# A change to a kernel

A Trainium2 kernel in raw Bass. Each change is traced through the code before it is run; then its result is given, and at the end why.

## The inputs

From the reference program:

~~~python
kernel_name = 'mk_recurrent_d1_jaxref_r8_5a8500'
~~~

The reference program's inputs, by name, type and shape:

~~~text
L0_attn_x: float32 [16, 512, 128]
L0_attn_time_maa_k: float32 [128]
L0_attn_time_maa_v: float32 [128]
L0_attn_time_maa_r: float32 [128]
L0_attn_time_decay: float32 [16]
L0_attn_time_faaaa: float32 [16]
L0_attn_Wr: float32 [128, 128]
L0_attn_br: float32 [128]
L0_attn_Wk: float32 [128, 128]
L0_attn_bk: float32 [128]
L0_attn_Wv: float32 [128, 128]
L0_attn_bv: float32 [128]
L0_attn_Wo: float32 [128, 128]
L0_attn_bo: float32 [128]
L0_ffn_gate_W: float32 [8, 128]
L0_ffn_w1_e: float32 [8, 128, 512]
L0_ffn_w3_e: float32 [8, 128, 512]
L0_ffn_w2_e: float32 [8, 512, 128]
L0_ffn_w1_s: float32 [8, 128, 64]
L0_ffn_w3_s: float32 [8, 128, 64]
L0_ffn_w2_s: float32 [8, 64, 128]
~~~

## The kernel

This version passes the check below. Parts that the changes do not touch are left out, as marked.

~~~python
import itertools
from contextlib import ExitStack
import numpy as np
import concourse.bass as bass
from concourse import mybir
F32, F16, I32 = mybir.dt.float32, mybir.dt.float16, mybir.dt.int32
ALU = mybir.AluOpType
ACT = mybir.ActivationFunctionType
AX = mybir.AxisListType.X
P = 128
HEADS, HD = 16, 8
Q = 64
CH = P // Q
GROUP = 32
GROUPS = P // GROUP
HPG = GROUP // HD
HALF = 64
SEQ = 512
TPS = SEQ // P
# ... lines 20 to 25 left out
SW = 2.0 ** 8
SY = 2.0 ** 6
CONST = {}
def constants(routed):
    p = np.arange(P)
    j, i = p % Q, np.arange(Q)
    parts = {
        "ident": np.eye(P),
        "not_before": -(p[:, None] >= p[None, :]).astype(np.float32),
        "head": (p[:, None] % HALF // HD == np.arange(HALF)[None, :] // HD) / (SW * SW),
        "first2": np.repeat(p[:, None] < 2, P, 1),
        "slot_y": ((p[:, None] // HD) % HPG == np.arange(HPG)[None, :]) * (SY / SW),
        "slot": (p[:, None] // HD) % HPG == np.arange(HPG)[None, :],
        "gap": np.maximum(i[None, :] - j[:, None] - 1, 0),
        "later": (i[None, :] > j[:, None]) / (SW * SW),
        "same": (i[None, :] == j[:, None]) / (SW * SW),
        "step": np.repeat(i[None, :], P, 0),
        "left": np.repeat(Q - 1 - i[None, :], P, 0),
# ... lines 44 to 51 left out
    at, out = 0, []
# ... lines 53 to 58 left out
def build(nc, nb, x, decay, per_head, maa, wT, bias, bias_rows, gateT, w1e, w3e, w2e, w1s, w3s, w2s, const, out):
# ... lines 60 to 66 left out
    NG = nb // 4
    NA = TPS * NG
# ... lines 69 to 71 left out
    r_rows, rd_rows, k_rows, kd_rows = [nc.dram_tensor(f"{name}_rows", (NA, P, 512), F32, kind="Internal").ap()
# ... lines 73 to 75 left out
    with ctx:
        def sb(name, shape, dt=F32):
            return ctx.enter_context(nc.sbuf_tensor(name, shape, dt))
        def carve(*regions):
            left = [[r, 0] for r in regions]
            def take(shape, dt=F32):
                n = int(np.prod(shape[1:]))
                words = n if dt != F16 else n // 2
                for r in left:
                    if r[1] + words <= r[0].shape[1]:
                        v = r[0][:, r[1]:r[1] + words]
                        r[1] += words
                        break
                else:
                    raise ValueError("no room")
                if dt != F32:
                    v = v.bitcast(dt)
                names = "abcde"[:len(shape) - 1]
                if len(names) > 1:
                    v = v.rearrange(f"p ({' '.join(names)}) -> p {' '.join(names)}", **dict(zip(names, shape[1:])))
                return v
# ... lines 97 to 101 left out
        sem = Semaphores()
# ... lines 103 to 107 left out
        xh = sb("xh", [P, nb * XS], F16)
        xl = sb("xl", [P, nb * XS], F16)
        wwords = sb("wwords", [P, (EXPERTS + 1) * EW])
        FREE_EXPERTS = 3
        wh = wwords[:, 0:wwords.shape[1] // 2].bitcast(F16)
        wl = wwords[:, wwords.shape[1] // 2:].bitcast(F16)
        stage = sb("stage", [P, 2, EW])
        ffn = sb("ffn", [P, NT, P])
        not_before = sb("not_before", [P, P], F16)
        ones16 = sb("ones16", [P, P], F16)
        take = carve(ffn[:, 0:NT // 2, :].rearrange("p a b -> p (a b)"))
# ... lines 119 to 124 left out
        gateh = sb("gateh", [P, EXPERTS], F16)
        gatel = sb("gatel", [P, EXPERTS], F16)
# ... lines 127 to 131 left out
        sx = sb("sx", [P, 2, RING, UNIT], F16)
        sxh, sxl = [sx[:, i, :, :] for i in range(2)]
        hidden = sb("hidden", [P, 8 * 2 * UNIT])
        take = carve(hidden[:, :])
        sg = take([P, 2, 2 * UNIT])
        gu = take([P, 2, 2 * UNIT])
        guh = take([P, 4, WIDE], F16)
        gul = take([P, 4, WIDE], F16)
# ... lines 140 to 143 left out
        take = carve(ffn[:, NT // 2:, :].rearrange("p a b -> p (a b)"))
# ... lines 145 to 148 left out
        chosen = take([P, NT, EXPERTS], F16)
# ... lines 150 to 158 left out
        take = carve(sx[:, :, :, :].rearrange("p a b c -> p (a b c)").bitcast(F32))
        block_i, lane_i = [take([P, NT, 2]).bitcast(I32) for i in range(2)]
        block16, lane16 = [take([P, SETS, LANES, 2], F16) for i in range(2)]
        count16 = take([P, NBLK], F16)
# ... lines 163 to 165 left out
        take = carve(ybuf[:, :, :, :].rearrange("p a b c -> p (a b c)"))
        base = take([P, 3, NBLK])
        early = carve(wwords[:, FREE_EXPERTS * EW // 2:EXPERTS * EW // 2])
        late = carve(rows[:, :, :].rearrange("p a b -> p (a b)"))
        hot_lane = late([P, LANE_SETS, LANES, P], F16)
        hot_block = late([P, BLOCK_SETS, LANES, NBLK], F16)
        posf = late([P, NT, 2])
        found = late([P, NBLK])
        signed = late([P, NBLK])
        full, room, most, own, rest, start, gap = [late([P, EXPERTS]) for i in range(7)]
        wide_to, narrow_to = [late([P, EXPERTS + 1]) for i in range(2)]
        over = late([P, EXPERTS, max(FULLS, RESTS)])
        eun = late([P, WIDES + NARROWS, EXPERTS - 1])
        eidf = sb("eidf", [P, WIDES + NARROWS])
        eid = sb("eid", [P, WIDES + NARROWS], I32)
        dec = sb("dec", [P, 1])
        hdc = sb("hdc", [P, 2 * HEADS])
        rate = sb("rate", [P, 1])
        nrate = sb("nrate", [P, 1])
        rates = sb("rates", [P, HEADS])
        wmat = sb("wmat", [P, HEADS, Q])
        wtmp = early([P, HEADS, Q])
        same = late([P, HEADS, Q])
        w32r = early([P, P])
        ws32r = early([P, 2, P])
        wk = sb("wk", [P, Q])
        wb = sb("wb", [P, Q])
        ws = sb("ws", [P, 1])
# ... lines 194 to 202 stand in the diff
        brh = late([P, 3 * P], F16)
        brl = late([P, 3 * P], F16)
        brw = sb("brw", [P, 3 * P], F16)
        f2 = sb("f2", [P, P], F16)
        f2y = sb("f2y", [P, P], F16)
        minus_one = f2
        take = carve(rows[:, :, :].rearrange("p a b -> p (a b)"))
        k32 = take([P, KRING, 512])
        take = carve(rows[:, KRING * 4:(KRING * 4 + 20), :].rearrange("p a b -> p (a b)"))
        rbuf = take([P, 2, WIDE])
        dbuf = take([P, 2, WIDE])
        ypair = take([P, 2, TPU, P])
        def ring_of(q):
            return (ybuf, ypair)[q % RING // 2][:, q % 2, :, :]
        def ring_pair(q):
            return (ybuf, ypair)[q % RING // 2][:, :, :, :]
        take = carve(stage[:, :, :].rearrange("p a b -> p (a b)"), wwords[:, :], hidden[:, :],
                     rows[:, NT // 4:, :].rearrange("p a b -> p (a b)"))
        first_state = take([P, NG, 4 * HALF])
        r32 = take([P, RRING, 512])
        rd32 = take([P, KRING, 512])
        kd32 = take([P, KRING, 512])
        rm = take([P, 2, HPG, 512])
        kv32 = take([P, 2, 4, 2, P])
        kt32, v32 = [kv32[:, :, :, i, :] for i in range(2)]
# ... lines 228 to 235 stand in the diff
        xin = take([P, 2, 4, P])
        res = take([P, 2, 512])
        x_rows = x.rearrange("b (t p) d -> b p t d", p=P)
        x_unit = x.rearrange("(g b) (t p) d -> g t p b d", b=4, p=P)
        moe_unit = [rows_out[k * NTOK:(k + 1) * NTOK, :].rearrange("(g b t p) d -> g t p b d", b=4, t=TPS, p=P)
                    for k in range(2)]
        out_unit = out.rearrange("(g b) (t p) d -> g t p b d", b=4, p=P)
        block = ctx.enter_context(nc.Block())
        V, A, T, G = nc.vector, nc.scalar, nc.tensor, nc.gpsimd
        def rep(ap, n):
            return ap.unsqueeze(2).to_broadcast([ap.shape[0], ap.shape[1], n])
        def rep_mid(ap, n):
            return ap.unsqueeze(1).to_broadcast([ap.shape[0], n, ap.shape[1]])
        def expert_of(k):
            return (k - 1) % (EXPERTS + 1)
        MIXED = 4
        FIRST = SHARED - MIXED
        EARLY_NARROWS = 2
        sorted_units = [("narrow", i) for i in range(EARLY_NARROWS)] + [("wide", i) for i in range(WIDES)]
# ... lines 255 to 280 left out
            return i + 1 == NS or first_step(i + 1)
        def flips_at(i):
            v, j = steps[i]
            todo = blocks_of.get(v + 1, [])
            at = j - (2 if wide(v) else 0) if len(todo) == 1 else j // 2 if wide(v) and j % 2 == 0 else -1 if wide(v) else j
            return [todo[at]] if 0 <= at < len(todo) else []
        def where(u):
            return u // NG, u % NG
        def of_step(j):
            u, c = divmod(j, 2)
            return u, c, u % NG
        def last_step(j):
            u, c, _ = of_step(j)
            return j - 1 if c else 2 * (u - NG) + 1
        def tile(u, b):
            tt, g = where(u)
            return (4 * g + b) * TPS + tt
        def of_unit(u, a):
            tt, g = where(u)
            v = a[:, 4 * g * TPS:4 * (g + 1) * TPS]
# ... lines 301 to 308 stand in the diff
            return range(i * NHOTS // HOT_SLOTS, (i + 1) * NHOTS // HOT_SLOTS) if 0 <= i < HOT_SLOTS else range(0)
        def hot_of(n):
            m, j = divmod(n, LANES)
            k, g = divmod(j, LANES // 2)
            return m, k, g
        def slot_of(n):
            return next(i for i in range(HOT_SLOTS) if n in hots(i))
        def set_half(m):
            return HOT_FIRST + slot_of(LANES * m)
        def block_sets(i):
            return [m for m in range(SETS) if set_half(m) == i]
        def pair(a):
            return a.rearrange("p (a b) -> p a b", b=2)
        def low_on_pool(i):
            return i < LOWS_FIRST or (i < HOT_FIRST + HOT_SLOTS + HOT_LAG and i % 2 == 0)
        def lows(i, on_pool):
            return sum(low_on_pool(j) == on_pool for j in range(i + 1))
        LOWS_FIRST = 12
# ... lines 327 to 333 left out
        NJ = 2 * NA
# ... lines 335 to 338 left out
        def splits_of(i):
            return [divmod(j + 3, 3) for j in range(3 * EXPERTS) if SPLIT_AT[j] == i]
        LATE_STEP = 72
        R_PARTS, PARTS = NA, 2 * NA
        PART_STEP = 75
        def part_at(i):
            n, r = divmod(i - PART_STEP, 4)
# ... lines 346 to 348 left out
        def last_half(a, p):
            return a[:, (NA - 1) % 2, 2 * p * P:2 * (p + 1) * P]
        def at(u):
            return 0 <= u < NA
# ... lines 353 to 359 left out
        def sync_program(e):
# ... lines 361 to 370 left out
            def sp_late():
                nc.sync.wait_ge(sem["normed_out"], 16 * nb)
                nc.sync.dma_start(w32[:], wT).then_inc(sem["late_in"], 16)
# ... lines 374 to 402 left out
            def sp_r(u):
# ... lines 404 to 406 left out
                if u >= RRING:
                    for q in range(0, HPG, 2):
# ... lines 409 to 450 left out
            def sp_end_last(p):
                tt, g = where(NA - 1)
# ... lines 453 to 485 left out
            for u in range(NA + 1):
                if u >= 1 and u + 2 < NA:
                    sp_rd(u + 2)
                if u + 2 < NA:
                    sp_moe(u + 2)
                if u + KRING < NA:
                    sp_kd(u + KRING)
                if u < NA:
                    sp_x(u)
                if 0 < u < NA:
                    sp_end(u - 1)
                if u == NA:
                    sp_end_last(0)
                    sp_end_last(1)
                if u + RRING < NA:
                    sp_r(u + RRING)
                if u + KRING < NA:
                    sp_k(u + KRING)
            for s in range(2):
                e.wait_ge(sem[f"stored{s}"], 16 * len(range(s, NA - 1, 2)))
            e.wait_ge(sem["stored_last"], 32)
        @block.gpsimd
        def pool_program(e):
            def pool_prologue():
                for t in (xh, xl):
                    for b in range(nb):
                        G.memset(t[:, b * XS:b * XS + 2], 0.0).then_inc(sem["zero_cols"], 1)
            def pool_gaps():
                G.wait_ge(sem["const_in"], 16)
                G.wait_ge(sem["rates"], 4)
                G.tensor_tensor(wtmp[:, :, :], rep(rates[:, :], Q), rep_mid(C("gap"), HEADS), ALU.mult).then_inc(sem["gaps"], 1)
            def pool_norm(b):
                G.wait_ge(sem["shift"], b + 1)
                for t in range(b * TPS + 1, (b + 1) * TPS):
                    G.tensor_scalar(rows[:, t, :], rows[:, t, :], rstd[:, t:t + 1], shift[:, t:t + 1],
                                    ALU.mult, ALU.add).then_inc(sem["normed_g"], 1)
            def pool_first_low(i):
                G.wait_ge(sem["gu_hi"], i + 1)
                G.tensor_tensor(gul[:, i % 4, :], gu[:, i % 2, :], guh[:, i % 4, :], ALU.subtract).then_inc(sem["gu_lo_first"], 1)
            def pool_sorted(q):
                if q == 0:
                    G.wait_ge(sem["normed_out"], 16 * nb)
                    G.wait_ge(sem["source"], 1)
                if q >= NXB:
                    G.wait_ge(sem["s_flipped"], q - NXB + 1)
                for t in range(TPU):
                    at = block_at[q] * TPU + t
                    G.indirect_dma_start(srows[:, q % NXB, t, :], None, rows_in,
                                         bass.IndirectOffsetOnAxis(source[:, at:at + 1], 0)
                                         ).then_inc(sem[f"s_in{q % NXB}"], 16)
            def pool_scatter(q):
                G.wait_ge(sem["y_out"], unit_of[q] + 1)
                if q == 0:
                    G.wait_ge(sem["dest"], 1)
                for t in range(TPU):
                    at = block_at[q] * TPU + t
                    G.indirect_dma_start(rows_out, bass.IndirectOffsetOnAxis(dest[:, at:at + 1], 0),
                                         ring_of(q)[:, t, :], None).then_inc(sem[f"y_stored{q % RING}"], 16)
            def pool_state0():
                G.wait_ge(sem["w_hi"], 3 * (EXPERTS + 1))
                G.wait_ge(sem["w_lo"], 3 * (EXPERTS + 1))
                G.memset(st[0], 0.0).then_inc(sem["ready"], 1)
            def pool_mask(j):
                u, c, g = of_step(j)
                if last_step(j) >= 0:
                    G.wait_ge(sem["state"], last_step(j) + 1)
                if j == 0:
                    G.wait_ge(sem["ready"], 1)
                    G.wait_ge(sem["down"], NU)
                    for i in range(2):
                        G.wait_ge(sem[f"part_stored{i}"], 32 * len(range(i, PARTS, 2)))
                if u >= 2:
                    G.wait_ge(sem["inter"], u - 1)
# ... lines 559 to 568 stand in the diff
                    G.wait_ge(sem["weighed0"], u + 1)
                    G.wait_ge(sem["weighed1"], u + 1)
                    G.tensor_tensor(p0, p0, picked[1][:, u % PRING, :, :], ALU.add).then_inc(sem["pair_added"], 1)
                else:
                    G.wait_ge(sem["pair_added"], u + 1)
                    if u == 0:
                        G.wait_ge(sem["y_out"], NU)
                    G.tensor_tensor(p0, p0, of_unit(u, ffn), ALU.add).then_inc(sem["moe"], 1)
            def pool_gate(u):
                s = u % 2
                G.wait_ge(sem["out_read"], u + 1)
                G.wait_ge(sem["moe_silu"], u + 1)
                G.tensor_tensor(res[:, s, :], res[:, s, :], picked[0][:, u % PRING, :, :].rearrange("p b d -> p (b d)"),
                                ALU.mult).then_inc(sem["gated_out"], 1)
            def pool_end(u):
                s = u % 2
                if u < NA - 2:
                    G.wait_ge(sem["gated_out"], u + 1)
                else:
                    G.wait_ge(sem["s_read"], 1)
                G.wait_ge(sem[f"x_again{s}"], 16 * (u // 2 + 1))
                G.tensor_tensor(res[:, s, :], res[:, s, :], xin[:, s, :, :].rearrange("p b d -> p (b d)"),
                                ALU.add).then_inc(sem["res"], 1)
            pool_prologue()
            pool_gaps()
            for b in range(nb):
                pool_norm(b)
            for i in range(FIRST_STEPS):
                if low_on_pool(i):
                    pool_first_low(i)
            for q in range(ROUTED + SCATTER_LAG):
                if q < ROUTED:
                    pool_sorted(q)
                if q >= SCATTER_LAG:
# ... lines 603 to 611 stand in the diff
                    pool_end(u - 2)
                if at(u):
                    pool_add(u, 0)
                    pool_add(u, 1)
                if at(u - 1) and u - 1 < NA - 2:
                    pool_gate(u - 1)
                if at(u + 1):
                    pool_mask(2 * (u + 1) + 1)
                if u - 1 in (NA - 3, NA - 2):
                    pool_end(u - 1)
        @block.scalar
        def act_program(e):
            def act_std(b):
                T4 = slice(b * TPS, (b + 1) * TPS)
                A.wait_ge(sem["mv"], (b + 1) * TPS)
                A.activation(std[:, T4], mv[:, T4, 1], ACT.Sqrt, bias=C("eps")).then_inc(sem["std"], 1)
            def act_flip(b):
                A.wait_ge(sem["flipped"], b + 1)
                A.copy(xh[:, b * XS + 2:(b + 1) * XS], psum[b % 4][:, :]).then_inc(sem["x_hi"], 1)
# ... lines 631 to 635 left out
            def act_rest(b):
                A.wait_ge(sem["x_rest"], b + 1)
                A.copy(xl[:, b * XS + 2:(b + 1) * XS], psum[b % 4][:, :]).then_inc(sem["x_lo"], 1)
# ... lines 639 to 641 left out
            def act_split_w(k, part):
# ... lines 643 to 649 left out
                A.mul(wh[:, e * EW + at:e * EW + at + WIDTH], stage[:, s, at:at + WIDTH], SW).then_inc(sem["w_hi"], 1)
            def act_route():
                A.wait_ge(sem["route"], ROUTE_CHOSEN)
                A.activation(ta[:, :, :], ta[:, :, :], ACT.Exp, scale=1.0 / SW).then_inc(sem["exps"], 1)
                A.activation(top[1][:, :], top[1][:, :], ACT.Exp, scale=1.0 / SW).then_inc(sem["exps"], 1)
            def act_sorted(q):
# ... lines 656 to 658 left out
                A.copy(sxh[:, q % RING, :], psum[6][:, q % 2 * UNIT:(q % 2 + 1) * UNIT]).then_inc(sem["s_hi"], 1)
            def act_up(i):
                A.wait_ge(sem["up"], i + 1)
                A.activation(sg[:, i % 2, :], psum[2 * (i % 2)][:, :], ACT.Silu, scale=1.0 / SW).then_inc(sem["silu"], 1)
            def act_split(i):
                A.wait_ge(sem["gated"], i + 1)
                A.copy(guh[:, i % 4, :], gu[:, i % 2, :]).then_inc(sem["gu_hi"], 1)
            def act_down(v):
# ... lines 667 to 671 left out
                if not routed(v):
                    s = index(v)
                    A.mul(ffn[:, s * TPS:(s + 1) * TPS, :].rearrange("p t d -> p (t d)"), src,
                          0.5 / 8 / SW / SW).then_inc(sem["y_out"], 1)
                else:
# ... lines 677 to 682 left out
                    if wide(v):
                        A.copy(ring_pair(q).rearrange("p b t d -> p (b t d)"), src).then_inc(sem["y_out"], 1)
                    else:
                        A.copy(ring_of(q).rearrange("p t d -> p (t d)"), src[:, 0:UNIT]).then_inc(sem["y_out"], 1)
# ... lines 687 to 704 left out
            def act_decays():
                A.wait_ge(sem["rates"], 5)
                A.wait_ge(sem["gaps"], 1)
                A.activation(wmat[:, :, :], wtmp[:, :, :], ACT.Exp, scale=-1.0).then_inc(sem["decays"], 1)
                A.activation(wk[:, :], C("left"), ACT.Exp, scale=nrate[:, :]).then_inc(sem["decays"], 1)
                A.activation(wb[:, :], C("step"), ACT.Exp, scale=nrate[:, :]).then_inc(sem["decays"], 1)
                A.activation(ws[:, :], rate[:, :], ACT.Exp, scale=-float(Q)).then_inc(sem["decays"], 1)
            def act_kv(u, i):
                A.wait_ge(sem["kv"], 2 * u + i + 1)
                if u >= 2 and i == 0:
                    A.wait_ge(sem["upd"], 2 * (u - 1))
                    A.wait_ge(sem["av"], 2 * (u - 1))
                A.copy(kv32[:, u % 2, 2 * i:2 * i + 2, :, :].rearrange("p s a c -> p (s a c)"), psum[0]).then_inc(sem["kv32"], 1)
            def act_inter(u):
                A.wait_ge(sem["inter"], u + 1)
                if u >= 2:
                    A.wait_ge(sem["ysel"], HPG * 2 * (u - 1))
                A.copy(yint[:, u % 2, :], psum[0]).then_inc(sem["yint"], 1)
            def act_mask(u, q):
                A.wait_ge(sem[f"r_in{u % RRING}"], 16 * (u // RRING + 1))
                if u == 0:
                    A.wait_ge(sem["down"], NU)
# ... lines 727 to 738 stand in the diff
                    A.wait_ge(sem["gates"], 2)
                for b in range(4):
                    at = tile(u, b)
                    i = A.mul(picked[k][:, u % PRING, b, :], picked[k][:, u % PRING, b, :], gates[k][:, at:at + 1])
                i.then_inc(sem[f"weighed{k}"], 1)
            def act_out(u):
                A.wait_ge(sem["s_out"], u + 1)
                if u >= 2:
                    A.wait_ge(sem[f"stored{u % 2}"], 16 * (u // 2))
                A.mul(res[:, u % 2, :], psum[1], 1.0 / SY / SW).then_inc(sem["out_read"], 1)
            def act_moe(u):
                A.wait_ge(sem["moe"], u + 1)
                p0 = picked[0][:, u % PRING, :, :]
                A.activation(p0, p0, ACT.Silu).then_inc(sem["moe_silu"], 1)
            act_rates()
            act_minus_one()
            act_decays()
            for b in range(nb + 4):
                if b < nb:
# ... lines 758 to 776 left out
                    filled = flips_at(i) or splits_of(i) or block_sets(i - 1)
                    if y is not None and not filled:
                        act_down(steps[y][0])
                    if part_at(i - 1) is not None:
                        act_part(part_at(i - 1))
                    act_split(i)
                    if y is not None and filled:
                        act_down(steps[y][0])
                else:
                    if y is not None:
                        act_down(steps[y][0])
                if i == 26:
                    act_route()
            for u in range(-2, NA + 3):
                if at(u - 1):
                    act_weigh(u - 1, 0)
                if at(u - 2) and u - 2 < NA - 2:
                    act_out(u - 2)
# ... lines 795 to 802 stand in the diff
                if at(u - 1):
                    act_moe(u - 1)
# ... lines 805 to 812 stand in the diff
        @block.vector
        def dve_program(e):
            def dve_prologue():
                V.wait_ge(sem["const_in"], 16)
                V.tensor_copy(not_before[:, :], C("not_before")).then_inc(sem["tri"], 1)
                V.tensor_copy(count16[:, :], C("count")[:, 0:NBLK]).then_inc(sem["counts16"], 1)
                V.memset(ones16[:, :], 1.0).then_inc(sem["tri"], 1)
                V.wait_ge(sem["gate_in"], 16)
                V.tensor_scalar(gate32[:, :], gate32[:, :], SW, None, ALU.mult).then_inc(sem["gate_s"], 1)
                V.wait_ge(sem["gate_s"], 1)
                V.tensor_copy(gateh[:, :], gate32[:, :]).then_inc(sem["gate_s"], 1)
                V.wait_ge(sem["gate_s"], 2)
                V.tensor_tensor(gatel[:, :], gate32[:, :], gateh[:, :], ALU.subtract).then_inc(sem["gate_s"], 1)
            def dve_rates():
                V.wait_ge(sem["rates"], 2)
                V.tensor_scalar(rate[:, :], rate[:, :], 200.0, None, ALU.min).then_inc(sem["rates"], 1)
                V.tensor_scalar(rates[:, :], rates[:, :], 200.0, None, ALU.min).then_inc(sem["rates"], 1)
                V.wait_ge(sem["rates"], 3)
                V.tensor_scalar(nrate[:, :], rate[:, :], -1.0, None, ALU.mult).then_inc(sem["rates"], 1)
            def dve_r_weights(step):
                if step == 0:
                    V.wait_ge(sem["mix_in"], 48)
                    V.tensor_scalar(omx[:, :], mx[:, :], -1.0, 1.0, ALU.mult, ALU.add).then_inc(sem["mixes"], 1)
                    V.tensor_scalar(brs[:, :], brk[:, :], SW, None, ALU.mult).then_inc(sem["mixes"], 1)
                    V.wait_ge(sem["mixes"], 2)
                    V.tensor_scalar(ws32r[:, 0, :], w32r[:, :], omx[:, 0:1], SW, ALU.mult, ALU.mult).then_inc(sem["mixes"], 1)
                    V.tensor_scalar(ws32r[:, 1, :], w32r[:, :], mx[:, 0:1], SW, ALU.mult, ALU.mult).then_inc(sem["mixes"], 1)
                if step == 1:
                    V.wait_ge(sem["mixes"], 4)
                    V.tensor_copy(wph[:, 0:4:3, :], ws32r[:, :, :]).then_inc(sem["mixes"], 1)
                    V.wait_ge(sem["mixes"], 5)
                    V.tensor_tensor(wpl[:, 0:4:3, :], ws32r[:, :, :], wph[:, 0:4:3, :], ALU.subtract).then_inc(sem["mixes"], 1)
                    V.wait_ge(sem["decays"], 4)
                    V.tensor_scalar(wb[:, :], wb[:, :], SY / SW, None, ALU.mult).then_inc(sem["mixes"], 1)
# ... lines 847 to 853 left out
            def dve_norm(b):
                T4 = slice(b * TPS, (b + 1) * TPS)
# ... lines 856 to 864 left out
            def dve_split_w(k, part):
# ... lines 866 to 870 left out
                V.scalar_tensor_tensor(wl[:, e * EW + at:e * EW + at + WIDTH], stage[:, s, at:at + WIDTH], SW,
                                            wh[:, e * EW + at:e * EW + at + WIDTH], ALU.mult, ALU.subtract).then_inc(sem["w_lo"], 1)
            def dve_choose(step):
# ... lines 874 to 880 left out
                if step == 1:
                    i = V.tensor_tensor(ta[:, :, :], logits, rep(top[0][:, :], EXPERTS), ALU.subtract)
# ... lines 883 to 922 left out
            def dve_rests():
                V.wait_ge(sem["route"], ROUTE_CHOSEN + 4)
                V.wait_ge(sem["zero_ends"], 2)
                V.tensor_tensor(own[:, :], wide_to[:, 1:EXPERTS + 1], wide_to[:, 0:EXPERTS], ALU.subtract).then_inc(sem["route"], 1)
# ... lines 927 to 937 left out
            def dve_starts():
# ... lines 939 to 943 left out
                V.scalar_tensor_tensor(gap[:, :], wide_to[:, 1:EXPERTS + 1], float(WIDE), start[:, :],
                                       ALU.mult, ALU.subtract).then_inc(sem["route"], 1)
            def dve_ranks(step):
                V.wait_ge(sem["route"], ROUTE_CHOSEN + 13 + step)
                if step == 0:
                    i = V.tensor_tensor(posn[:, :, :], posn[:, :, :], rep_mid(own[:, :], NT), ALU.subtract)
# ... lines 950 to 1021 left out
            def dve_unit_experts():
                for to, some in ((wide_to, slice(0, WIDES)), (narrow_to, slice(WIDES, WIDES + NARROWS))):
                    n = some.stop - some.start
                    V.tensor_tensor(eun[:, some, :], rep(C("count")[:, 0:n], EXPERTS - 1),
# ... lines 1026 to 1030 left out
            def dve_gates():
# ... lines 1032 to 1036 left out
                V.tensor_scalar(zsum[:, :], zsum[:, :], 0.5 / SW / SW, None, ALU.mult).then_inc(sem["gates"], 1)
                V.wait_ge(sem["gates"], 1)
                V.tensor_tensor(pick[:, :], top[1][:, :], zsum[:, :], ALU.mult).then_inc(sem["gates"], 1)
            def dve_sorted(q):
                V.wait_ge(sem["s_hi"], q + 1)
                V.tensor_tensor(sxl[:, q % RING, :], psum[6][:, q % 2 * UNIT:(q % 2 + 1) * UNIT], sxh[:, q % RING, :],
                                ALU.subtract).then_inc(sem["s_lo"], 1)
# ... lines 1044 to 1048 left out
            def dve_split(i):
                V.wait_ge(sem["gu_hi"], i + 1)
                V.tensor_tensor(gul[:, i % 4, :], gu[:, i % 2, :], guh[:, i % 4, :], ALU.subtract).then_inc(sem["gu_lo"], 1)
            def dve_part(n):
                w = wb if n < R_PARTS else wk
                V.wait_ge(sem["part_out"], n + 1)
                if n == 0:
                    V.wait_ge(sem["hot_used"], NHOTS)
                    V.wait_ge(sem["mixes"], 7)
                if n >= 2:
                    V.wait_ge(sem[f"part_stored{n % 2}"], 32 * (n // 2))
                V.tensor_tensor(dbuf[:, n % 2, :].rearrange("p (a i) -> p a i", i=Q),
                                rbuf[:, n % 2, :].rearrange("p (a i) -> p a i", i=Q),
                                rep_mid(w[:, :], WIDE // Q), ALU.mult).then_inc(sem["part_decayed"], 1)
            def dve_masks(step):
                if step == 0:
                    V.wait_ge(sem["decays"], 4)
                    V.tensor_tensor(wmat[:, :, :], wmat[:, :, :], rep_mid(C("later"), HEADS), ALU.mult).then_inc(sem["aconst"], 1)
                if step == 1:
                    V.tensor_tensor(same[:, :, :], rep(hdc[:, HEADS:2 * HEADS], Q), rep_mid(C("same"), HEADS), ALU.mult).then_inc(sem["aconst"], 1)
                if step == 2:
                    V.wait_ge(sem["aconst"], 2)
                    V.tensor_tensor(wmat[:, :, :], wmat[:, :, :], same[:, :, :], ALU.add).then_inc(sem["aconst"], 1)
            def dve_proj_weights(i):
# ... lines 1073 to 1084 stand in the diff
                        V.tensor_tensor(wpl[:, some, :], ws32[:, some, :], wph[:, some, :], ALU.subtract).then_inc(sem["aconst"], 1)
            def dve_bias_rows(step):
                if step == 0:
                    V.tensor_scalar(bro[0:2, :], bro[0:2, :], SW, None, ALU.mult).then_inc(sem["aconst"], 1)
                    V.wait_ge(sem["aconst"], 13)
                    V.tensor_copy(brh[0:2, :], bro[0:2, :]).then_inc(sem["aconst"], 1)
                    V.wait_ge(sem["aconst"], 14)
                    V.tensor_tensor(brl[0:2, :], bro[0:2, :], brh[0:2, :], ALU.subtract).then_inc(sem["aconst"], 1)
                if step == 1:
                    V.memset(brw[:, :], 0.0).then_inc(sem["aconst"], 1)
                    V.wait_ge(sem["aconst"], 16)
                    V.tensor_scalar(bro[0:2, :], brh[0:2, :], C("ident")[0:2, 0:1], None, ALU.mult).then_inc(sem["aconst"], 1)
                    V.wait_ge(sem["aconst"], 17)
                    V.scalar_tensor_tensor(brw[0:2, :], brl[0:2, :], C("ident")[0:2, 1:2], bro[0:2, :],
                                           ALU.mult, ALU.add).then_inc(sem["aconst"], 1)
                if step == 2:
                    V.tensor_copy(f2[:, :], C("first2")).then_inc(sem["aconst"], 1)
                    V.tensor_scalar(f2y[:, :], C("first2"), SY, None, ALU.mult).then_inc(sem["aconst_ready"], 1)
            def dve_state(j):
                u, c, g = of_step(j)
                V.wait_ge(sem["upd"], 2 * (u + 1))
                if j == 0:
                    V.wait_ge(sem["ready"], 1)
                if last_step(j) >= 0:
                    V.wait_ge(sem["state"], last_step(j) + 1)
                    V.wait_ge(sem[f"masked{1 - c}"], last_step(j) // 2 + 1)
                V.scalar_tensor_tensor(st[1 - c][:, g, :], st[c][:, g, :], ws[:, 0:1], psum[c][:, 0:4 * HALF],
                                       ALU.mult, ALU.add).then_inc(sem["state"], 1)
            def dve_decay(n, half):
                p = n % 2
                V.wait_ge(sem["local"], n + 1)
                if n >= 2:
                    V.wait_ge(sem["av"], n - 1)
                o = a32[:, p, 2 * half:2 * half + 2, :].rearrange("p g (b d) -> p g b d", b=2)
                a = banks[:, 2 + 2 * half:4 + 2 * half, :].rearrange("p g (b d) -> p g b d", b=2)
                w = wmat[:, 2 * half * HPG:2 * (half + 1) * HPG, :].rearrange("p (g q) i -> p g (q i)", q=HPG)
                V.tensor_tensor(o, a, w.unsqueeze(2).to_broadcast([P, 2, 2, HPG * Q]), ALU.mult).then_inc(sem["a_dec"], 1)
            def dve_select(n, heads):
                u, p = divmod(n, 2)
                if heads[0] == 0:
# ... lines 1125 to 1131 stand in the diff
                    if q > 0:
                        V.wait_ge(sem["ysel"], HPG * n + q)
                    first = av_bank(n)
                    y = banks[:, first:first + 2, :].rearrange("p c (b q i) -> p (c b) q i", b=2, q=HPG)[:, :, q, :]
                    V.scalar_tensor_tensor(pair(y32), y, C("slot_y")[:, q:q + 1], pair(y32 if q else yint),
                                           ALU.mult, ALU.add).then_inc(sem["ysel"], 1)
            def dve_gate(u):
                s = u % 2
                V.wait_ge(sem["s_out"], u + 1)
                V.wait_ge(sem["moe_silu"], u + 1)
                if u >= 2:
# ... lines 1143 to 1154 stand in the diff
                    V.wait_ge(sem["moe_silu"], NA)
                    V.wait_ge(sem[f"stored{(NA - 1) % 2}"], 16 * ((NA - 1) // 2))
                V.scalar_tensor_tensor(last_half(res, p), psum[4 + p][:, 0:2 * P], 1.0 / SY / SW,
                                       picked[0][:, (NA - 1) % PRING, 2 * p:2 * (p + 1), :].rearrange("p b d -> p (b d)"),
                                       ALU.mult, ALU.mult).then_inc(sem["gate_last"], 1)
            def dve_end_last(p):
                V.wait_ge(sem["gate_last"], p + 1)
                V.wait_ge(sem[f"x_again{(NA - 1) % 2}"], 16 * ((NA - 1) // 2 + 1))
                V.tensor_tensor(last_half(res, p), last_half(res, p),
                                xin[:, (NA - 1) % 2, 2 * p:2 * (p + 1), :].rearrange("p b d -> p (b d)"),
                                ALU.add).then_inc(sem["res_last"], 1)
            dve_stats(0)
            dve_prologue()
            dve_rates()
            for b in range(1, nb + 1):
                if b < nb:
                    dve_stats(b)
                dve_norm(b - 1)
            for part in range(3):
# ... lines 1174 to 1178 left out
            for i in range(NS):
# ... lines 1180 to 1201 left out
                late_at, odd = divmod(i - LATE_STEP, 2)
# ... lines 1203 to 1228 left out
                    dve_places(2 * (i - 10) + 1)
                if i == 14:
                    dve_unit_experts()
                if slot == HOT_SLOTS + HOT_LAG - 1:
                    dve_source()
                if slot == HOT_SLOTS + HOT_LAG:
                    dve_dest()
            for u in range(-2, NA + 3):
                if at(u):
                    dve_select(2 * u + 1, range(1))
                if at(u + 1):
                    dve_state(2 * (u + 1))
                if at(u):
                    dve_select(2 * u + 1, range(1, HPG))
                if at(u + 1):
                    dve_state(2 * (u + 1) + 1)
                    dve_decay(2 * (u + 1) + 1, 1)
                    dve_decay(2 * (u + 1) + 1, 0)
                    dve_select(2 * (u + 1), range(HPG))
# ... lines 1248 to 1255 stand in the diff
                dve_end_last(p)
        @block.tensor
        def pe_program(e):
            expert_at = {}
            def cols(t, g, shift):
                def of(tt):
                    v = t[:, 4 * g * XS:4 * (g + 1) * XS].rearrange("p (b s) -> p b s", s=XS)
                    return v[:, :, 2 + tt * P - shift:2 + (tt + 1) * P - shift]
                return of
            def pe_flip(b):
                if b == 0:
                    T.wait_ge(sem["const_in"], 16)
                normed(T, b)
                for t in range(TPS):
                    i = T.matmul(psum[b % 4][:, t * P:(t + 1) * P], rows[:, b * TPS + t, :], C("ident"), start=(t == 0), stop=(t == TPS - 1),
                                 is_transpose=True)
                i.then_inc(sem["flipped"], 1)
            def pe_rest(b):
# ... lines 1274 to 1355 left out
            def pe_down(i, load):
# ... lines 1357 to 1361 left out
                for n, (c, at, t) in enumerate(parts):
# ... lines 1363 to 1367 left out
                    s = slice(at + t * P, at + (t + 1) * P)
# ... lines 1369 to 1374 left out
            def pe_part(n):
# ... lines 1376 to 1383 left out
                if n == R_PARTS:
                    T.wait_ge(sem["aconst"], 12)
                i = 0
                for shift in range(2):
                    mh, ml = [cols(t, g, shift)(tt) for t in (xh, xl)]
                    for a, m in ((wph, mh), (wph, ml), (wpl, mh)):
# ... lines 1390 to 1392 left out
            def pe_kv(u, i):
# ... lines 1394 to 1404 left out
                for s in range(2):
# ... lines 1406 to 1410 left out
                    for shift in range(2):
                        ch, cl = cols(xh, g, shift)(tt)[:, b, :], cols(xl, g, shift)(tt)[:, b, :]
                        for a, m in ((ch, wph), (ch, wpl), (cl, wph)):
# ... lines 1414 to 1416 left out
            def pe_update(u):
# ... lines 1418 to 1422 left out
                for b in range(4):
                    for h in range(2):
                        M = slice(h * HALF, (h + 1) * HALF)
                        for c in range(CH):
                            R = slice(c * Q, (c + 1) * Q)
# ... lines 1428 to 1431 left out
            def pe_inter(u):
                T.wait_ge(sem["state"], 2 * u + 1)
                T.wait_ge(sem[f"rd_in{u % KRING}"], 16 * (u // KRING + 1))
                for c in range(CH):
                    j = 2 * u + c
                    T.wait_ge(sem[f"masked{c}"], u + 1)
                    for b in range(4):
                        X = slice(b * P + c * Q, b * P + (c + 1) * Q)
                        o = psum[0].rearrange("p (a c b i) -> p a c b i", a=2, c=CH, b=2)
                        for h in range(2):
                            R = slice(h * HALF, (h + 1) * HALF)
                            k = T.matmul(o[R, b // 2, c, b % 2, :], sm[R, j % 4, b * HALF:(b + 1) * HALF], rd32[R, u % KRING, X],
                                         start=True, stop=True)
                k.then_inc(sem["inter"], 1)
            def pe_local(n):
                u, p = divmod(n, 2)
                s = u % 2
                for q in range(0, HPG, 2):
# ... lines 1450 to 1456 left out
                for b in range(2):
                    for c in range(CH):
                        X = slice((2 * p + b) * P + c * Q, (2 * p + b) * P + (c + 1) * Q)
                        for g in range(GROUPS):
                            R = slice(g * GROUP, (g + 1) * GROUP)
                            k = T.matmul(psum[2 + g][c * Q:(c + 1) * Q, b * HPG * Q:(b + 1) * HPG * Q],
                                         k32[R, u % KRING, X], rm[R, s, :, X], start=True, stop=True)
                k.then_inc(sem["local"], 1)
            def pe_av(n):
                u, p = divmod(n, 2)
                s = u % 2
                T.wait_ge(sem["kv32"], 2 * u + 2)
                T.wait_ge(sem["a_dec"], 2 * n + 2)
                first = av_bank(n)
                if n == 0:
                    T.wait_ge(sem["s_lo"], ROUTED)
                    T.wait_ge(sem["part_out"], PARTS)
                elif n < NJ - 1:
                    T.wait_ge(sem["ysel"], HPG * n)
                for b in range(2):
                    for m in range(GROUPS):
                        M = slice(m * GROUP, (m + 1) * GROUP)
                        N = slice(b * HPG * Q, (b + 1) * HPG * Q)
                        for c in range(CH):
                            R = slice(c * Q, (c + 1) * Q)
                            k = T.matmul(psum[first + c][M, N], v32[R, s, 2 * p + b, M], a32[R, n % 2, m, N],
# ... lines 1483 to 1509 stand in the diff
                    pe_flip(b)
                if 1 <= b <= nb:
                    pe_rest(b - 1)
                if b >= 2:
                    pe_gate(b - 2)
            for i in range(NS + LAG):
                if i < NS:
                    pe_up(i)
                    if i == ROUTE_AT:
                        pe_route()
                    for n in hots(i - HOT_FIRST - HOT_LAG):
                        pe_hot(n)
                    for q in flips_at(i):
                        pe_sorted(q)
                if i >= LAG:
                    load = steps[i][0] + 1 if i < NS and last_step_of(i) and routed(steps[i][0] + 1) else None
                    pe_down(i - LAG, load)
                if i < NS and part_at(i) is not None:
                    pe_part(part_at(i))
            for u in range(-2, NA + 3):
# ... lines 1530 to 1533 left out
                if at(u - 2) and u - 2 < NA - 1:
                    pe_out(u - 2)
                if u - 2 == NA - 1:
# ... lines 1537 to 1572 left out
~~~

## The check

Each version is built for the chip and then run in the instruction-level simulator with its race detector on. The run must end, and the outputs must be finite and agree with the reference within bounds. A version can fail by a data race, a semaphore race, a deadlock, NaN or inf, wrong values, a read of memory that it has not written, or a refusal by the build. The simulator fills memory that was never written with NaN and refuses most reads of bytes that still belong to an earlier tile. The race detector takes semaphore waits and drains, with what follows from them, as order. Queue order serves between TensorE's matmuls and transposes, except in the row-tile case below; on another engine it does not order a compute instruction's write after an earlier compute instruction's read, whatever the distance. It also counts as data races, when nothing orders them, two engines on one PSUM bank and 32-partition quadrant, reads included; two matmuls from different row tiles of one tiling mode into one bank and quadrant; and two Pool instructions in which different Q7 cores both read or both write the same 16 partitions, the cores being counted from each operand's start partition. A wait on an engine's compute instruction covers its earlier compute instructions. Most reads of SBUF or PSUM bytes last written under another tensor's name are refused, padding included.

## Change 1, to the kernel above

~~~diff
--- before.py
+++ after.py
@@ -194,9 +194,10 @@
         mx = sb("mx", [P, 3])
         omx = sb("omx", [P, 3])
         w32 = late([P, 4, P])
-        ws32 = late([P, 7, P])
-        wph = sb("wph", [P, 7, P], F16)
-        wpl = sb("wpl", [P, 7, P], F16)
+        ws32 = late([P, 6, P])
+        wph = sb("wph", [P, 6, P], F16)
+        wpl = sb("wpl", [P, 6, P], F16)
+        wo32 = sb("wo32", [P, P])
         brk = sb("brk", [P, 2])
         brs = sb("brs", [P, 2])
         bro = late([P, 3 * P])
@@ -228,8 +229,6 @@
         a32 = take([P, 2, GROUPS, 2 * HPG * Q])
         yint = take([P, 2, 512])
         y32 = take([P, 2, 512])
-        yh = take([P, 2, 512], F16)
-        yl = take([P, 2, 512], F16)
         st = [first_state, take([P, NG, 4 * HALF])]
         sm = take([P, 4, 4 * HALF])
         picked = [take([P, PRING, 4, P]) for k in range(2)]
@@ -301,8 +300,8 @@
             return v.rearrange("p (b t) d -> p b t d", t=TPS)[:, :, tt, :]
         def by_chunk(a, u, p):
             return a[:, u % 2, 2 * p * P:2 * (p + 1) * P].rearrange("p (c b i) -> p b c i", c=CH, b=2)
-        def in_order(a, u, p):
-            return a[:, u % 2, 2 * p * P:2 * (p + 1) * P].rearrange("p (b c i) -> p b c i", c=CH, b=2)
+        def of_batch(a, u, b):
+            return by_chunk(a, u, b // 2)[:, b % 2, :, :]
         NHOTS = 2 * NT
         HOT_FIRST, HOT_SLOTS, HOT_LAG = 13, 24, 3
         def hots(i):
@@ -559,10 +558,6 @@
                 G.tensor_tensor(sm[:, j % 4, :].rearrange("p (b d) -> p b d", b=4),
                                 st[c][:, g, :].rearrange("p (b d) -> p b d", b=4),
                                 rep_mid(C("head"), 4), ALU.mult).then_inc(sem[f"masked{c}"], 1)
-            def pool_low(n):
-                u, p = divmod(n, 2)
-                G.wait_ge(sem["y_hi"], n + 1)
-                G.tensor_tensor(in_order(yl, u, p), by_chunk(y32, u, p), in_order(yh, u, p), ALU.subtract).then_inc(sem["y_lo"], 1)
             def pool_add(u, step):
                 p0 = picked[0][:, u % PRING, :, :]
                 if step == 0:
@@ -603,9 +598,6 @@
                     pool_scatter(q - SCATTER_LAG)
             pool_state0()
             for u in range(-2, NA + 3):
-                if at(u - 1) and u - 1 < NA - 1:
-                    pool_low(2 * (u - 1))
-                    pool_low(2 * (u - 1) + 1)
                 if at(u + 2):
                     pool_mask(2 * (u + 2))
                 if at(u - 2) and u - 2 < NA - 3:
@@ -727,12 +719,6 @@
                 if u >= 2:
                     A.wait_ge(sem["local"], 2 * (u - 1))
                 A.mul(rm[:, u % 2, q, :], r32[:, u % RRING, :], C("slot")[:, q:q + 1]).then_inc(sem[f"rmask{q // 2 * 2}"], 1)
-            def act_high(n):
-                u, p = divmod(n, 2)
-                A.wait_ge(sem["ysel"], HPG * (n + 1))
-                if u >= 2 and p == 0:
-                    A.wait_ge(sem["s_out"], u - 1)
-                A.copy(in_order(yh, u, p), by_chunk(y32, u, p)).then_inc(sem["y_hi"], 1)
             def act_weigh(u, k):
                 A.wait_ge(sem[f"picked{u % PRING}"], 32 * (u // PRING + 1))
                 if u == 0:
@@ -795,8 +781,6 @@
                 if at(u):
                     act_kv(u, 0)
                     act_kv(u, 1)
-                if at(u - 1):
-                    act_high(2 * (u - 1))
                 if at(u + 1):
                     act_mask(u + 1, 2)
                     act_mask(u + 1, 3)
@@ -805,8 +789,6 @@
                 if at(u + 1):
                     act_mask(u + 1, 0)
                     act_mask(u + 1, 1)
-                if at(u - 1):
-                    act_high(2 * (u - 1) + 1)
                 if at(u):
                     act_weigh(u, 1)
                     act_inter(u)
@@ -1073,12 +1055,12 @@
                 if i == 1:
                     V.wait_ge(sem["late_in"], 48)
                     V.wait_ge(sem["mixes"], 1)
-                    V.tensor_scalar(ws32[:, 6, :], w32[:, 3, :], SW, None, ALU.mult).then_inc(sem["aconst"], 1)
+                    V.tensor_scalar(wo32[:, :], w32[:, 3, :], SW, None, ALU.mult).then_inc(sem["aconst"], 1)
                 V.tensor_scalar(ws32[:, i, :], w32[:, i, :], omx[:, i:i + 1], SW, ALU.mult, ALU.mult).then_inc(sem["aconst"], 1)
                 V.tensor_scalar(ws32[:, 3 + i, :], w32[:, i, :], mx[:, i:i + 1], SW, ALU.mult, ALU.mult).then_inc(sem["aconst"], 1)
             def dve_proj_pair(step):
                 V.wait_ge(sem["aconst"], 8 + 2 * step)
-                for some in (slice(1, 3), slice(4, 7)):
+                for some in (slice(1, 3), slice(4, 6)):
                     if step == 0:
                         V.tensor_copy(wph[:, some, :], ws32[:, some, :]).then_inc(sem["aconst"], 1)
                     else:
@@ -1125,7 +1107,7 @@
                     V.wait_ge(sem["av"], n + 1)
                     V.wait_ge(sem["yint"], u + 1)
                     if u >= 2 and p == 0:
-                        V.wait_ge(sem["y_lo"], 2 * (u - 1))
+                        V.wait_ge(sem["s_out"], u - 1)
                 def pair(a):
                     return a[:, u % 2, 2 * p * P:2 * (p + 1) * P].rearrange("p (a i) -> p a i", i=Q)
                 for q in heads:
@@ -1143,12 +1125,6 @@
                     V.wait_ge(sem[f"stored{s}"], 16 * (u // 2))
                 V.scalar_tensor_tensor(res[:, s, :], psum[1], 1.0 / SY / SW, picked[0][:, u % PRING, :, :].rearrange("p b d -> p (b d)"),
                                        ALU.mult, ALU.mult).then_inc(sem["s_read"], 1)
-            def dve_low_last(p):
-                u = NA - 1
-                V.wait_ge(sem["y_hi"], 2 * u + p + 1)
-                if p == 0:
-                    V.wait_ge(sem["s_out"], u - 1)
-                V.tensor_tensor(in_order(yl, u, p), by_chunk(y32, u, p), in_order(yh, u, p), ALU.subtract).then_inc(sem["y_lo_last"], 1)
             def dve_gate_last(p):
                 V.wait_ge(sem["out_last"], p + 1)
                 if p == 0:
@@ -1248,8 +1224,6 @@
                 if at(u + 2):
                     dve_decay(2 * (u + 2), 1)
                     dve_decay(2 * (u + 2), 0)
-            for p in range(2):
-                dve_low_last(p)
             dve_gate(NA - 2)
             for p in range(2):
                 dve_gate_last(p)
@@ -1483,27 +1457,19 @@
                                          start=True, stop=True)
                 k.then_inc(sem["av"], 1)
             def pe_out(u):
-                T.wait_ge(sem["y_lo"], 2 * (u + 1))
+                T.wait_ge(sem["ysel"], HPG * 2 * (u + 1))
                 T.wait_ge(sem["state"], 2 * (u + 2))
-                s = u % 2
                 for b in range(4):
                     o = psum[1][:, b * P:(b + 1) * P]
-                    X = slice(b * P, (b + 1) * P)
                     T.matmul(o, f2y[:, :], brw[:, 2 * P:3 * P], start=True, stop=False)
-                    T.matmul(o, yh[:, s, X], wph[:, 6, :], start=False, stop=False)
-                    T.matmul(o, yh[:, s, X], wpl[:, 6, :], start=False, stop=False)
-                    k = T.matmul(o, yl[:, s, X], wph[:, 6, :], start=False, stop=True)
+                    k = T.matmul(o, of_batch(y32, u, b), wo32[:, :], start=False, stop=True)
                 k.then_inc(sem["s_out"], 1)
             def pe_out_last(p):
-                T.wait_ge(sem["y_lo_last"], p + 1)
-                s = (NA - 1) % 2
+                T.wait_ge(sem["ysel"], HPG * (2 * NA - 1 + p))
                 for b in range(2):
                     o = psum[4 + p][:, b * P:(b + 1) * P]
-                    X = slice((2 * p + b) * P, (2 * p + b + 1) * P)
                     T.matmul(o, f2y[:, :], brw[:, 2 * P:3 * P], start=True, stop=False)
-                    T.matmul(o, yh[:, s, X], wph[:, 6, :], start=False, stop=False)
-                    T.matmul(o, yh[:, s, X], wpl[:, 6, :], start=False, stop=False)
-                    k = T.matmul(o, yl[:, s, X], wph[:, 6, :], start=False, stop=True)
+                    k = T.matmul(o, of_batch(y32, NA - 1, 2 * p + b), wo32[:, :], start=False, stop=True)
                 k.then_inc(sem["out_last"], 1)
             for b in range(nb + 2):
                 if b < nb:
~~~

### Trace

1. Hunks in order.
- `ws32`, `wph`, `wpl` go from 7 slots to 6; `wo32` is a new [P, P] F32 tensor.
- `yh` and `yl` leave the carve, so later `take`s (`st[1]`, `sm`, `picked`, `xin`, `res`) move.
- `in_order` becomes `of_batch`, a [P, CH, Q] view of `y32`.
- `pool_low`, `act_high` and `dve_low_last` go with their calls, and so do semaphores `y_hi`, `y_lo`, `y_lo_last`.
- `dve_proj_weights` writes `wo32`; `dve_proj_pair` uses slots 4..5.
- `dve_select` waits for `s_out` at u - 1 instead of `y_lo`.
- `pe_out` and `pe_out_last` wait for `ysel` and use one fp32 matmul after the bias matmul.

2. Space. Each of `wph`, `wpl` loses 128 F16 = 256 B per partition, 512 B together. `wo32` adds 128 × 4 = 512 B. The net is zero. Both carves shrink. No new demand on space arises.

3. Who writes `wo32`? `V.tensor_scalar(wo32[:, :], w32[:, 3, :], SW, ...)` runs after `late_in` 48, with the same increment of `aconst` as before. The thresholds 8, 10, 12, 13 and onward keep their counts, since slice(4, 6) still gives two increments per step. The first reader is `pe_out(0)`, behind `ysel` 8, which the same DVE queue increments much later; a wait on an engine's compute instruction covers its earlier compute instructions. Slots 1, 2, 4, 5 are filled by the pair and 0, 3 by `wph[:, 0:4:3, :]`, so all six are written.

4. Is the operand layout right? `by_chunk` splits 256 columns as (c b i), with c stride 128, b stride 64. For b = 3: half 1, b % 2 = 1, chunk columns 256+64..+127 and 256+192..+255. Flattened order is c*64 + i, the token order that `in_order` wrote as (b c i). The stationary operand has 128 columns in two runs of 64, partitions in dim 0, and the output is [128, 128]. Both operands are F32 in SBUF, as in `pe_inter`. Later dims of an operand are element steps within the partition, so the shape is expressible.

5. Values. `slot_y` gives `y32` a factor SY, `wo32` has SW, the bias has SY in `f2y` and SW in `brw`; the readers multiply by `1.0 / SY / SW`. Fp32 replaces the hi/lo pair. Within each b the first matmul starts the group and the second adds; the next b's start clears bits of the bank, but the earlier b is already closed. The two matmuls write identical columns, so the mixed input types meet only in fp32 PSUM.

6. Counts of `ysel`. DVE order is select(0) at u = -1, then (1), (2), ..., each adding HPG = 4. `pe_out(0)` waits 8: n = 0 and 1. `pe_out(3)` waits 32: n up to 7. `pe_out_last(0)` waits 4(2NA - 1), n up to 2NA - 2; p = 1 waits 8NA, all. Those are the halves that each reads.

7. WAR on `y32`. Slot u % 2 is rewritten by select(2u) after `s_out` >= u - 1, hence after `pe_out(u-2)`. For u = 2 that is `pe_out(0)`. For u = NA - 1 it is `pe_out(NA-3)`. The p = 1 half follows on the same DVE after that wait. `pe_out_last` has no later writer.

8. Can the new wait lock? DVE selects 2U in its iteration U - 1, whereas PE issues `pe_out(U-2)` in iteration U, and `pe_av(2U+1)` waits for select(2U). That looks circular. But select(2U) already needs `av` 2U + 1, and `pe_av(2U)` waits `kv32` 2U + 2, made by `act_kv(U)`. In ACT iteration U `act_out(U-2)` comes before `act_kv(U)` and waits `s_out` U - 1. The bound U - 2 < NA - 2 holds for every U up to NA - 1. So the passing chain already put `pe_out(U-2)` before select(2U); the new wait adds no dependency.
`pe_out(U-2)` itself needs select up to 2U - 3 and state up to j = 2U - 1, both in DVE iterations up to U - 2.

9. Waits that left with the removed blocks. Formerly `pe_out(u)` was behind `y_hi` in ACT iteration u + 1, hence behind `act_out(u-1)` reading psum[1]. Now it has `state` 2(u+2), which needs `upd` of unit u + 1. `pe_update(u+1)` must consume `kt32` of that unit; its wait lines are not shown. Independently, the output of `pe_update` goes into psum[1] too. From what is shown, `act_kv(u+1)` follows `act_out(u-1)` on ACT, so the `kv32` data order carries the protection. Pool's removed work protected nothing else visible: `masked`, `inter`, `gated_out`, `pair_added` are waited for explicitly. `act_inter` keeps its own `ysel` wait for `yint`.

10. Last unit. `pe_out_last(0)` formerly ran after all selects, because `dve_low_last` followed them on DVE. It may now write psum[4] while select(2NA - 1) reads `banks[:, first:first+2]`. Does `av_bank(NJ-1)` name bank 4? Its definition is left out. The missing `ysel` wait for n = NJ - 1 says the last pair differs from the preceding one. Only if it includes bank 4 would there be a bank conflict; the printed lines do not show it. Decay reads of bank 4 are covered by `a_dec` 2n + 2 = 4NA in `pe_av(NJ-1)`, given that it is issued earlier, as the loop's shape implies.

11. Moved carves. `bro`, `brh`, `brl` move 128 words lower, over the former slot 6, which had no alias inside `late`. `st[1]`, `sm`, `picked`, `xin`, `res` may cross a region edge. `pool_mask` at j = 0 waits `down` NU and all `part_stored`; `dve_state(0)` comes after `upd` and `ready`; `res` is written after `s_out`. The guards of the `picked` and `xin` loads and the region sizes are left out, so nothing there can be counted.

12. Weighing. No printed line gives a certain fault. The riskiest new access is the PE read of `y32` directly, closed by `T.wait_ge(sem["ysel"], HPG * 2 * (u + 1))` and, for reuse, `V.wait_ge(sem["s_out"], u - 1)`. The residue is a possible data race at bank 4 or in the shifted carve, both in unseen lines. The forecast is a pass.

Verdict before the run: it passes the check (chance of passing: 77 in 100).

### Result

The version was refused by the build.

~~~text
AssertionError: matmul: the stationary operand (lhsT) lowers to [[4096, 128], [128, 2], [1, 64]], which must be a [K, M] pattern with exactly one free dimension (got 3 dims including the partition dim); slice or rearrange lhsT so its free dims merge (the compiler back end: "RHS AP can only have one free dimension")
  line 1537, in kernel: build(nc, nb, *[aps[k] for k in arrays], out)
  line 1231, in build: @block.tensor
  line 1501, in pe_program: pe_out(u - 2)
  line 1465, in pe_out: k = T.matmul(o, of_batch(y32, u, b), wo32[:, :], start=False, stop=True)
~~~

## Trying a fix

The build refuses `lhsT` in `pe_out(u - 2)`: [[4096, 128], [128, 2], [1, 64]] has two free dimensions, and a stationary operand may have one. It is `of_batch(y32, u, b)`. `by_chunk` splits 256 columns as (c b i), so for one b the two chunks start 128 words apart while each holds Q = 64. The [128, 2] and [1, 64] entries cannot merge. The removed `yh` and `yl` were written through `in_order`, which closed that gap. The change's direct use of `y32` set it off, and `pe_out_last` has the same slip. A repair must give each stationary operand exactly one free dimension. Taking chunks separately on TensorE leaves the banks, `yint`, `y32` and the count of `ysel` alone; a reordered write in `dve_select` would need a further free dimension.

~~~diff
--- before.py
+++ after.py
@@ -1461,14 +1461,16 @@
                 T.wait_ge(sem["state"], 2 * (u + 2))
                 for b in range(4):
-                    o = psum[1][:, b * P:(b + 1) * P]
-                    T.matmul(o, f2y[:, :], brw[:, 2 * P:3 * P], start=True, stop=False)
-                    k = T.matmul(o, of_batch(y32, u, b), wo32[:, :], start=False, stop=True)
+                    for c in range(CH):
+                        o = psum[1][c * Q:(c + 1) * Q, b * P:(b + 1) * P]
+                        T.matmul(o, f2y[:, 0:Q], brw[:, 2 * P:3 * P], start=True, stop=False)
+                        k = T.matmul(o, of_batch(y32, u, b)[:, c, :], wo32[:, :], start=False, stop=True)
                 k.then_inc(sem["s_out"], 1)
             def pe_out_last(p):
                 T.wait_ge(sem["ysel"], HPG * (2 * NA - 1 + p))
                 for b in range(2):
-                    o = psum[4 + p][:, b * P:(b + 1) * P]
-                    T.matmul(o, f2y[:, :], brw[:, 2 * P:3 * P], start=True, stop=False)
-                    k = T.matmul(o, of_batch(y32, NA - 1, 2 * p + b), wo32[:, :], start=False, stop=True)
+                    for c in range(CH):
+                        o = psum[4 + p][c * Q:(c + 1) * Q, b * P:(b + 1) * P]
+                        T.matmul(o, f2y[:, 0:Q], brw[:, 2 * P:3 * P], start=True, stop=False)
+                        k = T.matmul(o, of_batch(y32, NA - 1, 2 * p + b)[:, c, :], wo32[:, :], start=False, stop=True)
                 k.then_inc(sem["out_last"], 1)
             for b in range(nb + 2):
~~~

Each stationary operand is now 64 adjacent words. Chunk c lands on partitions c*Q onward, so token order holds. The columns of `f2y` are equal, so `f2y[:, 0:Q]` gives the same bias. Both chunks contract over 128 partitions, hence share a row tile, and their groups lie in different quadrants. The final `k` still follows all matmuls, so counts stay. What may surface is a hidden race at bank 4 or in the shifted carve; a pass is likelier. Chance of passing: 77 in 100.

The patched version passed the check.

The run confirms that both output loops build, run to the end and agree with the reference; it was not run on a chip. The cure adds no wait and keeps direct fp32 reading of `y32`. It gives up the smaller matmul count: each b takes four matmuls, where the change had two. That the bias matmul needs splitting is not proven. No race at bank 4 or in the shifted carve surfaced; the lines that would decide either by reading are left out. One sentence above is loose: only the `y32` operands are 64 adjacent words, while `f2y[:, 0:Q]` is 64 adjacent F16 elements, which fill 32 words.

## Why change 1 failed

The deciding rule comes from the build's own message: a stationary operand must be a [K, M] pattern with exactly one free dimension. Two free dimensions of more than one element each count as one only where the outer step equals the inner step times the inner count, and here the other batch's columns lie between the two runs.

Before the change, `act_high`, `pool_low` and `dve_low_last` met the rule: each wrote its result in token order, so the matmul read the plain slice `yh[:, s, X]` or `yl[:, s, X]`.

On a chip. The build refuses this version, so no program exists and nothing reaches a chip.

The trace in hindsight. Step 4 went wrong. It worked out the two runs correctly, then closed with "so the shape is expressible". That rests on the general rule that later dims are element steps within a partition; the narrower limit on a stationary operand was assumed absent.

Its comparison "as in `pe_inter`" concerns only the F32 type and SBUF, and there it is true, but it is no precedent for the layout: the stationary `sm[R, j % 4, b * HALF:(b + 1) * HALF]` has one free dimension. In the printed matmuls of the passing kernel, a free pattern of two dimensions such as `rm[R, s, :, X]` in `pe_local` appears on the moving side, not as lhsT.

Step 12 inherited the error: it put the remaining risk in unseen lines alone, while the refused operand stood in printed ones.

Step 10 left open a possible conflict on psum[4]. The patched version keeps the same `ysel` wait in `pe_out_last` and passed, so the check found no such race there. The counts in steps 2, 6 and 8 recompute correctly.

To carry over. When a change removes a copy that reordered data and feeds the source view straight to a matmul, write out the stationary operand's [step, count] list and check that its free dims merge into one; a multi-dimensional pattern accepted as the moving operand is no precedent for it.
